# A change to a kernel

A Trainium2 kernel in raw Bass. Each change is traced through the code before it is run; then its result is given, and at the end why.

## The inputs

From the reference program:

~~~python
kernel_name = 'mk_vit_tower_cls_d1_tok_img256_r4_dd69ae'
~~~

The reference program's inputs, by name, type and shape:

~~~text
x: float32 [16, 3, 64, 64]
cls_tok: float32 [1, 1, 64]
L0_tok_ln1_g: float32 [192]
L0_tok_ln1_b: float32 [192]
L0_tok_W1: float32 [192, 64]
L0_tok_b1: float32 [64]
L0_tok_ln2_g: float32 [64]
L0_tok_ln2_b: float32 [64]
L0_tok_Wp1: float32 [64, 64]
L0_tok_bp1: float32 [64]
L0_tok_lnp_g: float32 [64]
L0_tok_lnp_b: float32 [64]
L0_tok_Wp2: float32 [64, 64]
L0_tok_bp2: float32 [64]
L0_attn_Wq: float32 [64, 64]
L0_attn_Wk: float32 [64, 64]
L0_attn_Wv: float32 [64, 64]
L0_attn_bias_table: float32 [1023, 8]
L0_attn_ln_gamma: float32 [64]
L0_attn_ln_beta: float32 [64]
L0_ffn_attention_mask: float32 [8, 1, 1, 1024]
L0_ffn_wr: float32 [64, 1]
L0_ffn_br: float32 [1]
L0_ffn_w1: float32 [64, 256]
L0_ffn_b1: float32 [256]
L0_ffn_w2: float32 [256, 64]
L0_ffn_b2: float32 [64]
~~~

## The kernel

This version passes the check below. Parts that the changes do not touch are left out, as marked.

~~~python
from contextlib import ExitStack
import numpy as np
import concourse.bass as bass
from concourse import mybir
F32 = mybir.dt.float32
BF16 = mybir.dt.bfloat16
I32 = mybir.dt.int32
ALU = mybir.AluOpType
ACT = mybir.ActivationFunctionType
AX = mybir.AxisListType.X
B, J, E, H, D = 16, 64, 64, 8, 8
NP = B // 2
S = 3 * J + 1
PF = 192
PK = PF // 2
NT = 8
HID = 256
U = S + 2 * J
KEEP = int(0.5 * S) - 1
ROUNDS = (KEEP + 7) // 8
SPARE = 8 * ROUNDS - KEEP
TAKEN = -3.0e38
G = 4
GC = 2 * S
BT = (5, 3, 6, 2)
CB = (5, 3, 6, 2)
RB = (4, 7, 1, 0)
UB = ((5, 7), (3, 1), (6, 0))
WB = 4
FB = (2, 4)
MB = (0, 6, 2, 4)
PAIRS = 2 * G
SLOTS = 4
KB, QB, VB = (4, 4), (2, 5), (1, 0)
NC = NP // 2
HG = H // 2
SB, TB = ((2, 3), (6, 7)), 4
PVB = (1, 0, 1, 0)
TABLE = [(0, 0), (1, 0), (0, 1), (1, 1)]
TURN_BANK = {(0, 0): 6, (0, 1): 7, (1, 0): 5, (1, 1): 3}
LN_EXP = "natural_log_exp_and_others"
EPS = 1e-5
CONST = [("cent", 128), ("same_head", 128), ("headmask", HG), ("half", 2)]
TOKW = [("wp1", 64), ("wp2", 64), ("b1", 1), ("bp1", 1), ("bp2", 1), ("cls", 1), ("g2", 1), ("b2", 1),
        ("g3", 1), ("b3", 1), ("a_gamma", 1), ("a_beta", 1), ("ffn_b2", 1)]
ATTW = [("wp2_bd", 128), ("wq_bd", 128), ("wk_bd", 128), ("wv_bd", 128), ("wv", 64), ("wv_pair", 128)]
FFNW = [("ffn_w1", 256), ("ffn_w2", 128), ("ffn_b1", 2), ("wr_rows", NP * 32)]
def columns(fields):
    at, out = 0, {}
    for name, n in fields:
        out[name] = (at, at + n)
        at += n
    return out, at
def row_of(p):
    return 32 * (p % 4) + 2 * (p // 4)
def bc(ap, axis, n):
    shape = list(ap.shape)
    return ap.unsqueeze(axis).broadcast_to(shape[:axis] + [n] + shape[axis:])
def build(nc, patches_tm, w1_pack, identity, const, tokw, attw, ffnw, toeplitz, table_cls,
          vx_start, br, out):
    with ExitStack() as ctx:
        def sb(name, *shape, dtype=F32):
            return ctx.enter_context(nc.sbuf_tensor(name, list(shape), dtype))
        def sem(name):
            return ctx.enter_context(nc.semaphore(name))
        banks = ctx.enter_context(nc.psum_tensor("bank", [128, 8, 512], F32))
# ... lines 67 to 78 left out
        def view(tile, fields, name):
            a, b = columns(fields)[0][name]
            return tile[:, a:b]
        ident, cent, half = idn[:, :], view(cst, CONST, "cent"), view(cst, CONST, "half")
        w1 = w1p[:, 0:2 * E].rearrange("p (c f) -> p c f", c=2)
        warm = sb("warm", 128, 512, dtype=BF16)
        eps = sb("eps", 128, 1)
        inv_pf = sb("inv_pf", PK, PK)
        one = sb("one", 128, 1)
        same = sb("same", 128, 128)
        same_image = same[:, :]
        gw = sb("gw", PK, 2, E)
        gwc = sb("gwc", PK, 2, E)
        gws = sb("gws", PK, 2)
        gwf = sb("gwf", PK, 2, E)
        raw = sb("raw", 128, 2)
        ccol = sb("ccol", 128, 4)
        neg_g3 = sb("neg_g3", 128, 1)
        neg_b3 = sb("neg_b3", 128, 1)
        cap = sb("cap", 128, 1)
        wg = sb("wg", 128, E)
        wgs = sb("wgs", 128, 1)
        wg_bd = sb("wg_bd", 128, 128)
        wp2s = sb("wp2s", 128, 1)
        wp2c_bd = sb("wp2c_bd", 128, 128)
        st = sb("st", 128, NT, 6)
        st_d = sb("st_d", 128, NT)
        st_s = sb("st_s", 128, NT)
        st_q = sb("st_q", 128, NT)
        st_v = sb("st_v", 128, NT)
        lnv = sb("lnv", 128, NT)
        rs1 = sb("rs1", 128, NT)
        us = sb("us", 128, 512)
        ys = sb("ys", 128, 512)
        sq = sb("sq", 128, 512)
        rt = sb("rt", 128, 512)
        y2 = sb("y2", 128, 512)
        zn = sb("zn", 128, 512)
        zk = sb("zk", 128, 512)
        zp = sb("zp", 128, 512)
        sg = sb("sg", 128, 512)
        h1T = sb("h1T", 128, 512)
        hbias = sb("hbias", 128, 1)
        hb = sb("hb", 128, NP, J + 1)
        xT = sb("xT", 128, NP, J)
        xTm = sb("xTm", 128, NP, J)
        csq = sb("csq", 128, 1)
        rsc = sb("rsc", 128, 1)
        xclsT = sb("xclsT", 128, 1)
        qcls = sb("qcls", 128, 1)
        neg_kcls = sb("neg_kcls", 128, 1)
        vcls = sb("vcls", 128, E)
        qcls_m = sb("qcls_m", 128, 128)
        kT = sb("kT", 128, NP * J)
        qT = sb("qT", 128, NP, J)
        k_h = sb("k_h", 128, NP, HG, J)
        vT = sb("vT", 128, NP, J)
        vx = sb("vx", 128, NP, 4, 4, D + 1)
        mx0 = sb("mx0", 128, NC, 2, 8)
        mx = sb("mx", 128, NC, 2, 8)
        e_in = sb("e_in", 128, 2, 8, J)
        e = sb("e", 128, 2, 8 * J)
        eT = sb("eT", 128, 2, 4, 128)
        ec = sb("ec", 128, NC, 2, 8)
        den = sb("den", 128, NC, 16)
        rden = sb("rden", 128, NC, 16)
        o = sb("o", 128, NC, 2 * J)
        pvT = sb("pvT", 128, NP, J)
        cq_m0 = sb("cq_m0", 128, NP)
        cq_m = sb("cq_m", 128, NP)
        cq_in = sb("cq_in", 128, NP, J)
        cq_e = sb("cq_e", 128, NP, J)
        cq_c = sb("cq_c", 128, NP)
        cq_s = sb("cq_s", 128, NP)
        cq_den = sb("cq_den", 128, NP)
        cq_r = sb("cq_r", 128, NP)
        cq_v = sb("cq_v", 128, NP, J)
        cq_n = sb("cq_n", 128, NP)
        cq_o = sb("cq_o", 128, NP)
        rT = sb("rT", 128, 4, S)
        cfac0 = sb("cfac0", 128, 2, H)
        cfac = sb("cfac", 128, 2, H)
        cterm = sb("cterm", 128, 2, H, D)
        tb = sb("tb", 128, 2, B, E)
        zz = sb("zz", 128, G, 2, S)
        zq = sb("zq", 128, G, GC)
        rstd = sb("rstd", 128, G, GC)
        zr = sb("zr", 128, G, 2, S)
        h2 = sb("h2", 128, G, 2, S)
        x2 = sb("x2", 128, G, GC)
        xh = sb("xh", 128, G, GC)
        gl = sb("gl", 128, 2 * SLOTS, GC)
        wts = sb("wts", 128, S + SPARE)
        cur = sb("cur", 128, 2, S + SPARE)
        top8 = sb("top8", 128, ROUNDS, 8)
        mw = sb("mw", 128, S)
        yb = zz[:, :, :, :].rearrange("p g a q -> p g (a q)")
        yw = zr[:, :, :, :].rearrange("p g a q -> p g (a q)")
        res = zq
        names = """
            in_w1 in_tokw in_tm0 in_tm1 turned_psum pfm_ready in_ident in_const in_attw in_toep in_ffnw in_br
            set_pool in_vx gw_ready colmean_ready gwc_ready gwf_ready wg_ready wg_bd_ready wp2s_ready
            wp2c_ready raw0_psum raw0_ready c0_psum c0_ready c23_psum c23_ready raw1_psum raw1_ready
            c1_psum c1_ready neg_ready cap_ready csq_ready csv_psum rsc_ready xclsT_ready cls_psum
            cls_qkv qm_ready hbias_ready hbc_ready st_ready st_d_ready st_v_ready ln_done rs1_ready
            u_psum us_ready r1_psum ys_ready sq2_ready var2_psum rs2_ready y2_ready z_psum sq3_ready
            var3_psum rs3_ready zn_ready zk_ready zp_ready e1_ready l1_ready sig_ready h1_ready h_psum
            sq4_ready var4_psum rs4_ready xT_ready hf_psum hb_ready
            fold_psum rT_ready xTm_ready kT_ready kh0_ready kh1_ready rsum_psum cfac_ready
            cterm_ready tb0_ready tb_ready k_psum q_psum q0_ready q1_ready
            ein_ready eT_psum e_ready tb_psum pv_psum eT_ready ec_ready
            pvT_ready o_ready pvT_psum den_ready v_psum vx_ready vx2_ready vt_psum vT_ready cq_psum cq_mx cq_in_ready cq_e_ready
            cq_s_ready cq_v_ready cq_den_ready cq_n_ready cq_r_ready cq_o_ready s_psum mx0_ready
            mx_ready rden_ready bT_psum zz_ready zc_psum hc_psum zq_ready hq_ready
            zvar_psum hvar_psum zrs_ready hrs_ready zr_ready h2_ready x2_ready xh_ready wts_psum
            wts_ready top_ready rep_ready mw_ready mwb_psum
            f1_psum gl_ready f2_psum yb_ready yw_ready res01_ready res23_ready out_done
        """.split()
        s = {n: sem(n) for n in names}
        block = ctx.enter_context(nc.Block())
        @block.sync
        def _(sp):
            sp.dma_start(w1p[:, :], w1_pack).then_inc(s["in_w1"], 16)
            sp.dma_start(ptm[:, 0:2, :], patches_tm[:, 0:2, :]).then_inc(s["in_tm0"], 16)
            sp.dma_start(ptm[:, 4:6, :], patches_tm[:, 4:6, :]).then_inc(s["in_tm1"], 16)
            sp.wait_ge(s["in_tm0"], 32)
            sp.wait_ge(s["in_tm1"], 32)
            sp.dma_start(atw[:, :], attw).then_inc(s["in_attw"], 16)
            sp.dma_start(toep[:, :, :], toeplitz).then_inc(s["in_toep"], 16)
            sp.dma_start(tcls[:, :, :], table_cls).then_inc(s["in_toep"], 16)
            sp.dma_start(cst[:, :], const).then_inc(s["in_const"], 16)
            sp.dma_start(vx[:, :, :, :, :].rearrange("p a b t c -> p (a b t c)"), vx_start).then_inc(s["in_vx"], 16)
            sp.dma_start(ffw[:, :], ffnw).then_inc(s["in_ffnw"], 16)
            sp.dma_start(br_col[:, :], br.unsqueeze(0).broadcast_to([128, 1])).then_inc(s["in_br"], 16)
            for g in range(G):
                if g < 3:
                    sp.wait_ge(s["res01_ready"], g + 1)
                if g > 1:
                    sp.wait_ge(s["res23_ready"], g - 1)
                sp.dma_start(out[:, g, :], res[:, g, :]).then_inc(s["out_done"], 16)
            sp.wait_ge(s["out_done"], 16 * G)
        @block.gpsimd
        def _(pool):
            pool.memset(warm[:, :], 1.0).then_inc(s["set_pool"], 1)
            pool.memset(inv_pf[:, :], 1.0 / PF).then_inc(s["set_pool"], 1)
            pool.memset(eps[:, :], EPS).then_inc(s["set_pool"], 1)
            pool.memset(one[:, :], 1.0).then_inc(s["set_pool"], 1)
            pool.memset(same[:, :], 0.0).then_inc(s["set_pool"], 1)
            pool.memset(wg_bd[:, :], 0.0).then_inc(s["set_pool"], 1)
            pool.memset(wp2c_bd[:, :], 0.0).then_inc(s["set_pool"], 1)
            pool.memset(wts[:, S:], -TAKEN).then_inc(s["set_pool"], 1)
            pool.wait_ge(s["set_pool"], 8)
            for i in range(2):
                r = slice(64 * i, 64 * i + 64)
                pool.memset(same[r, r], 1.0).then_inc(s["set_pool"], 1)
            pool.wait_ge(s["xclsT_ready"], 1)
            def relative_tokens(a):
                pool.wait_ge(s["xT_ready"], a + 1)
                pool.tensor_scalar(xTm[:, 4 * a:4 * a + 4, :], xT[:, 4 * a:4 * a + 4, :], xclsT[:, 0:1], None,
                                   ALU.subtract).then_inc(s["xTm_ready"], 1)
            relative_tokens(0)
            pool.wait_ge(s["cfac_ready"], 2)
            pool.wait_ge(s["cls_qkv"], 3)
            for t, n in ((0, 128), (1, J + 1)):
                pool.tensor_tensor(cterm[0:n, t, :, :], vcls[0:n, :].rearrange("p (h d) -> p h d", h=H),
                                   bc(cfac[0:n, t, :], 2, D), ALU.mult).then_inc(s["cterm_ready"], 1)
            relative_tokens(1)
            pool.wait_ge(s["kT_ready"], 2)
            for h in (0, 1):
                pool.tensor_scalar(k_h[:, 4:8, h, :], kT[:, 256:512].rearrange("p (a j) -> p a j", a=4),
                                   view(cst, CONST, "headmask")[:, h:h + 1], None, ALU.mult)\
                    .then_inc(s["kh1_ready"], 1)
            pool.wait_ge(s["cterm_ready"], 2)
            for n, (t, g) in enumerate(TABLE):
                rows_t = 128 if t == 0 else J + 1
                if n == 2:
                    pool.wait_ge(s["cq_e_ready"], 2)
                    pool.wait_ge(s["vT_ready"], 1)
                    pool.tensor_tensor(cq_v[:, :, :], cq_e[:, :, :], vT[:, :, :], ALU.mult)\
                        .then_inc(s["cq_v_ready"], 1)
                pool.wait_ge(s["tb0_ready"], n + 1)
                pool.tensor_tensor(
                    tb[0:rows_t, t, :, 32 * g:32 * g + 32], tb[0:rows_t, t, :, 32 * g:32 * g + 32],
                    bc(cterm[0:rows_t, t, 4 * g:4 * g + 4].rearrange("p h d -> p (h d)"), 1, B), ALU.add)\
                    .then_inc(s["tb_ready"], 1)
            for g in range(G):
                pool.wait_ge(s["x2_ready"], g + 1)
                pool.tensor_tensor(xh[:, g, :], x2[:, g, :], h2[:, g].rearrange("p a q -> p (a q)"),
                                   ALU.add).then_inc(s["xh_ready"], 1)
            pool.wait_ge(s["xh_ready"], 2)
            for g in range(2):
                pool.wait_ge(s["yw_ready"], g + 1)
                pool.tensor_tensor(res[:, g, :], yw[:, g, :], xh[:, g, :], ALU.add).then_inc(s["res01_ready"], 1)
            pool.wait_ge(s["xh_ready"], 3)
            pool.wait_ge(s["yw_ready"], 3)
            pool.tensor_tensor(res[:, 2, 0:S], yw[:, 2, 0:S], xh[:, 2, 0:S], ALU.add).then_inc(s["res01_ready"], 1)
        @block.scalar
        def _(act):
            act.dma_start(idn[:, :], identity).then_inc(s["in_ident"], 16)
            act.dma_start(ptm[:, 2:4, :], patches_tm[:, 2:4, :]).then_inc(s["in_tm0"], 16)
            act.dma_start(tkw[:, :], tokw).then_inc(s["in_tokw"], 16)
            act.dma_start(ptm[:, 6:8, :], patches_tm[:, 6:8, :]).then_inc(s["in_tm1"], 16)
            act.preload_act_table_set(LN_EXP)
            lns = [0]
            cols = (slice(0, 256), slice(256, 512))
            def inverse_std(dst, mid, src, scale, done):
                act.activation(mid, src, ACT.Ln, bias=eps[:, :], scale=scale).then_inc(s["ln_done"], 1)
                lns[0] += 1
                act.wait_ge(s["ln_done"], lns[0])
                return act.activation(dst, mid, ACT.Exp, scale=-0.5).then_inc(s[done], 1)
            act.wait_ge(s["set_pool"], 4)
            def patches_out(a, c):
                act.wait_ge(s["turned_psum"], (1, 2, 4, 3)[2 * a + c])
                act.activation(pfm[:, a, c].rearrange("p t n -> p (t n)"), bank[TURN_BANK[a, c]][0:PK, :], ACT.Copy)\
                    .then_inc(s["pfm_ready"], 1)
            def patch_std(a):
                act.wait_ge(s["st_v_ready"], a + 1)
                inverse_std(rs1[:, 4 * a:4 * a + 4], lnv[:, 4 * a:4 * a + 4], st_v[:, 4 * a:4 * a + 4], 1.0 / PF,
                            "rs1_ready")
            def square2(a):
                act.wait_ge(s["ys_ready"], a + 1)
                act.wait_ge(s["c0_ready"], 1)
                act.activation(sq[:, cols[a]], ys[:, cols[a]], ACT.Square, bias=ccol[:, 0:1])\
                    .then_inc(s["sq2_ready"], 1)
            def square3(a):
                act.wait_ge(s["z_psum"], a + 1)
                act.wait_ge(s["c1_ready"], 1)
                act.activation(sq[:, cols[a]], bank[2 + a][:, 0:256], ACT.Square, bias=ccol[:, 1:2])\
                    .then_inc(s["sq3_ready"], 1)
            def square4(a):
                act.wait_ge(s["h_psum"], a + 1)
                act.activation(sq[:, cols[a]], bank[4 + a][:, 0:256], ACT.Square, bias=ccol[:, 2:3])\
                    .then_inc(s["sq4_ready"], 1)
            def std2(a):
                act.wait_ge(s["var2_psum"], a + 1)
                inverse_std(rt[:, cols[a]], rt[:, cols[a]], bank[2 + a][:, 0:256], 1.0 / E, "rs2_ready")
            def std3(a):
                act.wait_ge(s["var3_psum"], a + 1)
                inverse_std(rt[:, cols[a]], rt[:, cols[a]], bank[4 + a][:, 0:256], 1.0 / E, "rs3_ready")
            def std4(a):
                act.wait_ge(s["var4_psum"], a + 1)
                inverse_std(rt[:, cols[a]], rt[:, cols[a]], bank[2 - 2 * a][:, 0:256], 1.0 / E,
                            "rs4_ready")
            def sigmoid_exp(a):
                act.wait_ge(s["zk_ready"], a + 1)
                act.wait_ge(s["neg_ready"], 2)
                act.activation(sg[:, cols[a]], zk[:, cols[a]], ACT.Exp, bias=neg_b3[:, :]).then_inc(s["e1_ready"], 1)
            def sigmoid_ln(a):
                act.wait_ge(s["e1_ready"], a + 1)
                act.activation(sg[:, cols[a]], sg[:, cols[a]], ACT.Ln, bias=one[:, :]).then_inc(s["l1_ready"], 1)
            def sigmoid_end(a):
                act.wait_ge(s["l1_ready"], a + 1)
                act.activation(sg[:, cols[a]], sg[:, cols[a]], ACT.Exp, scale=-1.0).then_inc(s["sig_ready"], 1)
# ... lines 332 to 357 left out
            def keys(a):
                act.wait_ge(s["k_psum"], a + 1)
                act.wait_ge(s["cls_qkv"], 2)
                act.activation(kT[:, 256 * a:256 * a + 256], bank[KB[a]][:, 0:256], ACT.Identity, bias=neg_kcls[:, :])\
                    .then_inc(s["kT_ready"], 1)
            def queries():
                act.wait_ge(s["q_psum"], 2)
                act.activation(qT[:, 4:8, :].rearrange("p a j -> p (a j)"), bank[QB[1]][:, 0:256],
                               ACT.Copy, scale=E ** -0.5).then_inc(s["q1_ready"], 1)
# ... lines 367 to 374 left out
            def values_out(a):
                act.wait_ge(s["v_psum"], a + 1)
                act.wait_ge(s["in_vx"], 16)
                act.activation(vx[0:64, 4 * a:4 * a + 4, :, 0::2, 0:D].rearrange("p a b t d -> p (a b) t d"),
                               bank[VB[a]][0:64, 0:256].rearrange("p (a t d) -> p a t d", t=2, d=D), ACT.Copy)\
                    .then_inc(s["vx_ready"], 1)
            def exps(c, g):
                act.wait_ge(s["ein_ready"], 2 * c + g + 1)
                if c:
                    act.wait_ge(s["eT_psum"], 2 * c + g - 1)
                act.activation(e[:, g, :], e_in[:, g].rearrange("p h k -> p (h k)"), ACT.Exp)\
                    .then_inc(s["e_ready"], 1)
            def table_out(n):
                t, g = TABLE[n]
                rows_t = 128 if t == 0 else J + 1
                act.wait_ge(s["tb_psum"], n + 1)
                act.activation(tb[0:rows_t, t, :, 32 * g:32 * g + 32],
                               bank[5][0:rows_t, :].rearrange("p (a f) -> p a f", a=B), ACT.Copy)\
                    .then_inc(s["tb0_ready"], 1)
            def weights_out(c, g):
                act.wait_ge(s["eT_psum"], 2 * c + g + 1)
                if c:
                    act.wait_ge(s["pv_psum"], c)
                t = bank[SB[1][1] if (c, g) == (NC - 1, 1) else TB]
                act.activation(eT[:, g].rearrange("p a n -> p (a n)"), t[:, :], ACT.Copy)\
                    .then_inc(s["eT_ready"], 1)
            def class_key_exp(c):
                act.wait_ge(s["mx_ready"], c + 1)
                act.activation(ec[:, c].rearrange("p i (g h) -> p i g h", g=2),
                               mx[:, c].rearrange("p g (i h) -> p i g h", i=2), ACT.Exp, scale=-1.0)\
                    .then_inc(s["ec_ready"], 1)
            def softmax_part_out(c):
                act.wait_ge(s["pvT_psum"], c + 1)
                act.activation(pvT[:, 2 * c:2 * c + 2, :],
                               bank[PVB[c]][:, 256:256 + 2 * J].rearrange("p (a j) -> p a j", a=2), ACT.Copy)\
                    .then_inc(s["pvT_ready"], 1)
            def residual_rows_out():
                act.wait_ge(s["hf_psum"], 1)
                act.wait_ge(s["hbias_ready"], 1)
                act.activation(hb[:, :, 0:J], bank[7][:, :].rearrange("p (a j) -> p a j", a=NP), ACT.Identity,
                               bias=hbias[:, :]).then_inc(s["hb_ready"], 1)
            def values_rows_out():
                act.wait_ge(s["vt_psum"], 1)
                act.activation(vT[:, :, :], bank[1][:, :].rearrange("p (a j) -> p a j", a=NP), ACT.Copy)\
                    .then_inc(s["vT_ready"], 1)
            def class_query_exp():
                act.wait_ge(s["cq_in_ready"], 1)
                act.activation(cq_e[:, :, :], cq_in[:, :, :], ACT.Exp).then_inc(s["cq_e_ready"], 1)
                act.activation(cq_c[:, :], cq_m[:, :], ACT.Exp, scale=-1.0).then_inc(s["cq_e_ready"], 1)
# ... lines 424 to 461 left out
            def squares(name, g):
                act.wait_ge(s["zc_psum" if name == "z" else "hc_psum"], g + 1)
                act.activation(zq[:, g, :], bank[CB[g]][:, 0:GC], ACT.Square)\
                    .then_inc(s["zq_ready" if name == "z" else "hq_ready"], 1)
            def inverse_stds(name, g):
                act.wait_ge(s["zvar_psum" if name == "z" else "hvar_psum"], g + 1)
                inverse_std(rstd[:, g, :], rstd[:, g, :], bank[RB[g]][:, 0:GC], 1.0 / E,
                            "zrs_ready" if name == "z" else "hrs_ready")
# ... lines 470 to 489 left out
            def ffn_out(g):
                act.wait_ge(s["f2_psum"], 2 * g + 2)
                act.activation(yb[:, g, :], bank[FB[g % 2]][:, 0:GC], ACT.Identity, bias=view(tkw, TOKW, "ffn_b2"))\
                    .then_inc(s["yb_ready"], 1)
# ... lines 494 to 504 left out
        def _(dve):
            dve.wait_ge(s["in_w1"], 16)
            for c in range(2):
                dve.tensor_scalar(gw[:, c, :], w1[:, c, :], w1p[:, 2 * E + c:2 * E + c + 1], None, ALU.mult)\
                    .then_inc(s["gw_ready"], 1)
            dve.wait_ge(s["colmean_ready"], 1)
            dve.tensor_tensor(gwc[:, :, :], gw[:, :, :], bc(bank[0][0:PK, 0:E], 1, 2), ALU.subtract)\
                .then_inc(s["gwc_ready"], 1)
            dve.wait_ge(s["gwc_ready"], 1)
            dve.tensor_reduce(gws[:, :], gwc[:, :, :], AX, ALU.add).then_inc(s["gwc_ready"], 1)
            dve.wait_ge(s["gwc_ready"], 2)
            dve.scalar_tensor_tensor(gwf[:, :, :], bc(gws[:, :], 2, E), -1.0 / E, gwc[:, :, :],
# ... lines 517 to 519 left out
            def second_weights():
                dve.wait_ge(s["in_tokw"], 16)
                dve.tensor_scalar(wg[:, :], view(tkw, TOKW, "wp1"), view(tkw, TOKW, "g2"), None, ALU.mult, ALU.add,
                                  accum_out=wgs[:, :]).then_inc(s["wg_ready"], 1)
            def second_weights_diagonal():
                dve.wait_ge(s["wg_ready"], 1)
                dve.wait_ge(s["set_pool"], 6)
                for i in range(2):
                    r = slice(64 * i, 64 * i + 64)
                    dve.scalar_tensor_tensor(wg_bd[r, r], wgs[r, :].broadcast_to([64, E]), -1.0 / E, wg[r, :],
                                             ALU.mult, ALU.add).then_inc(s["wg_bd_ready"], 1)
            def third_weights():
                dve.tensor_reduce(wp2s[:, :], view(tkw, TOKW, "wp2"), AX, ALU.add).then_inc(s["wp2s_ready"], 1)
                dve.wait_ge(s["wp2s_ready"], 1)
                dve.wait_ge(s["set_pool"], 8)
                for i in range(2):
                    r = slice(64 * i, 64 * i + 64)
# ... lines 537 to 539 left out
            def first_shift_sum():
                dve.wait_ge(s["in_tokw"], 16)
                dve.wait_ge(s["raw0_psum"], 1)
                dve.tensor_tensor(raw[:, 0:1], bank[1][:, 0:1], view(tkw, TOKW, "b1"), ALU.add)\
                    .then_inc(s["raw0_ready"], 1)
            def first_shift():
                dve.wait_ge(s["c0_psum"], 1)
                dve.wait_ge(s["raw0_ready"], 1)
                dve.scalar_tensor_tensor(ccol[:, 0:1], bank[1][:, 4:5], -1.0 / E, raw[:, 0:1], ALU.mult, ALU.add)\
                    .then_inc(s["c0_ready"], 1)
            def second_shift_sum():
                dve.wait_ge(s["raw1_psum"], 1)
                dve.tensor_tensor(raw[:, 1:2], bank[1][:, 8:9], view(tkw, TOKW, "bp1"), ALU.add)\
                    .then_inc(s["raw1_ready"], 1)
            def second_shift():
                dve.wait_ge(s["c1_psum"], 1)
                dve.wait_ge(s["raw1_ready"], 1)
                dve.scalar_tensor_tensor(ccol[:, 1:2], bank[1][:, 5:6], -1.0 / E, raw[:, 1:2], ALU.mult, ALU.add)\
                    .then_inc(s["c1_ready"], 1)
            def third_shift():
                a0 = columns(TOKW)[0]["bp2"][0]
                dve.wait_ge(s["c23_psum"], 1)
                dve.scalar_tensor_tensor(ccol[:, 2:4], bank[0][:, 64:66], -1.0 / E, tkw[:, a0:a0 + 2],
                                         ALU.mult, ALU.add).then_inc(s["c23_ready"], 1)
            def small_columns():
                dve.tensor_scalar(neg_g3[:, :], view(tkw, TOKW, "g3"), -1.0, None, ALU.mult).then_inc(s["neg_ready"], 1)
                dve.tensor_scalar(neg_b3[:, :], b3, -1.0, None, ALU.mult).then_inc(s["neg_ready"], 1)
                dve.tensor_scalar(cap[:, :], b3, 60.0, None, ALU.add).then_inc(s["cap_ready"], 1)
                dve.tensor_tensor(hbias[:, :], view(tkw, TOKW, "bp2"), view(tkw, TOKW, "a_beta"), ALU.add)\
                    .then_inc(s["hbias_ready"], 1)
                dve.tensor_scalar(hb[:, :, J], view(tkw, TOKW, "cls").broadcast_to([128, NP]),
                                  view(tkw, TOKW, "a_beta"), None, ALU.add).then_inc(s["hbc_ready"], 1)
            def first_out(a):
                dve.wait_ge(s["u_psum"], a + 1)
                dve.tensor_copy(us[:, cols[a]], bank[2 + a][:, 0:256]).then_inc(s["us_ready"], 1)
            def patch_stats_load(a):
                dve.wait_ge(s["in_tm0" if a == 0 else "in_tm1"], 32)
                for t in range(4 * a, 4 * a + 4):
                    dve.bn_stats(st[:, t, :], ptm[:, t, :]).then_inc(s["st_ready"], 1)
# ... lines 579 to 588 left out
            def scaled(a):
                dve.wait_ge(s["us_ready"], a + 1)
                dve.wait_ge(s["r1_psum"], a + 1)
                dve.tensor_tensor(ys[:, cols[a]], us[:, cols[a]], bank[4 + a][:, 0:256], ALU.mult)\
                    .then_inc(s["ys_ready"], 1)
            def normal2(a):
                dve.wait_ge(s["rs2_ready"], a + 1)
                dve.scalar_tensor_tensor(y2[:, cols[a]], ys[:, cols[a]], ccol[:, 0:1], rt[:, cols[a]],
                                         ALU.add, ALU.mult).then_inc(s["y2_ready"], 1)
# ... lines 598 to 606 left out
            def silu(a):
                dve.wait_ge(s["zp_ready"], a + 1)
                dve.wait_ge(s["sig_ready"], a + 1)
                dve.tensor_tensor(h1T[:, cols[a]], zp[:, cols[a]], sg[:, cols[a]], ALU.mult)\
                    .then_inc(s["h1_ready"], 1)
            def normal4(a):
                dve.wait_ge(s["rs4_ready"], a + 1)
                dve.scalar_tensor_tensor(xT[:, 4 * a:4 * a + 4, :].rearrange("p a j -> p (a j)"),
                                         bank[4 + a][:, 0:256], ccol[:, 2:3], rt[:, cols[a]],
                                         ALU.add, ALU.mult).then_inc(s["xT_ready"], 1)
            def fold_out(i):
                dve.wait_ge(s["fold_psum"], 2 - i)
                src = bank[6 + i][:, 0:2 * S].rearrange("p (b q) -> p b q", b=2)
                dve.tensor_copy(rT[:, 2 * i:2 * i + 2, :], src).then_inc(s["rT_ready"], 1)
# ... lines 621 to 636 left out
            normal2(0)
            second_shift()
            normal2(1)
            dve.wait_ge(s["rsc_ready"], 1)
            dve.tensor_tensor(xclsT[:, :], ccol[:, 3:4], rsc[:, :], ALU.mult).then_inc(s["xclsT_ready"], 1)
            dve.wait_ge(s["neg_ready"], 1)
            dve.wait_ge(s["cap_ready"], 1)
            normal3(0)
            dve.wait_ge(s["cls_psum"], 1)
            dve.tensor_scalar(qcls[:, :], bank[1][:, 16:17], E ** -0.5, None, ALU.mult).then_inc(s["cls_qkv"], 1)
            dve.tensor_scalar(neg_kcls[:, :], bank[1][:, 17:18], -1.0, None, ALU.mult).then_inc(s["cls_qkv"], 1)
            dve.tensor_copy(vcls[:, :], bank[1][:, 64:128]).then_inc(s["cls_qkv"], 1)
            normal3(1)
            silu(0)
            fold_out(1)
            fold_out(0)
            silu(1)
            dve.wait_ge(s["in_const"], 16)
            dve.wait_ge(s["cls_qkv"], 2)
            dve.tensor_scalar(qcls_m[:, :], view(cst, CONST, "same_head"), qcls[:, :], None, ALU.mult)\
                .then_inc(s["qm_ready"], 1)
            normal4(0)
            def queries():
                dve.wait_ge(s["q_psum"], 1)
                dve.tensor_scalar(qT[:, 0:4, :].rearrange("p a j -> p (a j)"), bank[QB[0]][:, 0:256],
                                  E ** -0.5, None, ALU.mult).then_inc(s["q0_ready"], 1)
            def head_keys(h):
                dve.wait_ge(s["kT_ready"], 1)
                dve.tensor_scalar(k_h[:, 0:4, h, :], kT[:, 0:256].rearrange("p (a j) -> p a j", a=4),
                                  view(cst, CONST, "headmask")[:, h:h + 1], None, ALU.mult).then_inc(s["kh0_ready"], 1)
            def class_query():
                dve.wait_ge(s["cq_psum"], 1)
                dve.tensor_reduce(cq_m0[:, :], bank[0][:, :].rearrange("p (a j) -> p a j", a=NP), AX, ALU.max)\
                    .then_inc(s["cq_mx"], 1)
                dve.wait_ge(s["cq_mx"], 1)
                dve.tensor_scalar(cq_m[:, :], cq_m0[:, :], 0.0, None, ALU.max).then_inc(s["cq_mx"], 1)
                dve.wait_ge(s["cq_mx"], 2)
                dve.tensor_tensor(cq_in[:, :, :], bank[0][:, :].rearrange("p (a j) -> p a j", a=NP),
                                  bc(cq_m[:, :], 2, J), ALU.subtract).then_inc(s["cq_in_ready"], 1)
            def class_query_sums():
                dve.wait_ge(s["cq_e_ready"], 2)
                dve.tensor_reduce(cq_s[:, :], cq_e[:, :, :], AX, ALU.add).then_inc(s["cq_s_ready"], 1)
                dve.wait_ge(s["cq_s_ready"], 1)
                dve.scalar_tensor_tensor(cq_den[:, :], cq_c[:, :], 1.0 / 3.0, cq_s[:, :], ALU.mult, ALU.add)\
                    .then_inc(s["cq_den_ready"], 1)
                dve.wait_ge(s["cq_den_ready"], 1)
                dve.reciprocal(cq_r[:, :], cq_den[:, :]).then_inc(s["cq_r_ready"], 1)
            def class_query_end():
                dve.wait_ge(s["cq_v_ready"], 1)
                dve.tensor_reduce(cq_n[:, :], cq_v[:, :, :], AX, ALU.add).then_inc(s["cq_n_ready"], 1)
                dve.wait_ge(s["cq_r_ready"], 1)
                dve.wait_ge(s["cq_n_ready"], 1)
                dve.tensor_tensor(cq_o[:, :], cq_n[:, :], cq_r[:, :], ALU.mult).then_inc(s["cq_o_ready"], 1)
            def softmax_in(c):
                sc = [banks[:, SB[g][0]:SB[g][0] + 2, 0:256].rearrange("p i (h k) -> p i h k", k=J)
                      for g in range(2)]
                dve.wait_ge(s["s_psum"], c + 1)
                for g in range(2):
                    dve.tensor_reduce(mx0[:, c, g, :].rearrange("p (i h) -> p i h", i=2), sc[g], AX, ALU.max).then_inc(s["mx0_ready"], 1)
                dve.wait_ge(s["mx0_ready"], 2 * c + 2)
                dve.tensor_scalar(mx[:, c], mx0[:, c], 0.0, None, ALU.max).then_inc(s["mx_ready"], 1)
                dve.wait_ge(s["mx_ready"], c + 1)
                for g in range(2):
                    if c:
                        dve.wait_ge(s["e_ready"], 2 * c + g - 1)
                    dve.tensor_tensor(e_in[:, g].rearrange("p (i h) k -> p i h k", i=2), sc[g],
                                      bc(mx[:, c, g, :].rearrange("p (i h) -> p i h", i=2), 3, J), ALU.subtract)\
                        .then_inc(s["ein_ready"], 1)
            def normalise(c):
                pv = bank[PVB[c]][:, 0:144].rearrange("p (n d) -> p n d", d=D + 1)
                dve.wait_ge(s["pv_psum"], c + 1)
                dve.wait_ge(s["ec_ready"], c + 1)
                dve.scalar_tensor_tensor(den[:, c, :], ec[:, c].rearrange("p i h -> p (i h)"), 1.0 / 3.0, pv[:, :, D],
                                         ALU.mult, ALU.add).then_inc(s["den_ready"], 1)
                dve.wait_ge(s["den_ready"], c + 1)
                dve.reciprocal(rden[:, c, :], den[:, c, :]).then_inc(s["rden_ready"], 1)
                dve.wait_ge(s["rden_ready"], c + 1)
                dve.tensor_tensor(o[:, c, :].rearrange("p (n d) -> p n d", d=D), pv[:, :, 0:D],
                                  bc(rden[:, c, :], 2, D), ALU.mult).then_inc(s["o_ready"], 1)
            def values_out(a):
                dve.wait_ge(s["v_psum"], a + 1)
                dve.wait_ge(s["in_vx"], 16)
                dve.tensor_copy(vx[64:128, 4 * a:4 * a + 4, :, 1::2, 0:D].rearrange("p a b t d -> p (a b) t d"),
                                bank[VB[a]][64:128, 0:256].rearrange("p (a t d) -> p a t d", t=2, d=D))\
                    .then_inc(s["vx2_ready"], 1)
            dve.wait_ge(s["rsum_psum"], 1)
            dve.wait_ge(s["in_toep"], 32)
            for t, n in ((0, 128), (1, J + 1)):
                dve.scalar_tensor_tensor(cfac[0:n, t, :], bank[1][0:n, 32 + 8 * t:40 + 8 * t], 1.0,
                                         tcls[0:n, t, :], ALU.add, ALU.add).then_inc(s["cfac_ready"], 1)
            head_keys(0)
            head_keys(1)
            queries()
            values_out(0)
            normal4(1)
            softmax_in(0)
            values_out(1)
            softmax_in(1)
            class_query()
            softmax_in(2)
            normalise(0)
            softmax_in(3)
            normalise(1)
            class_query_sums()
            class_query_end()
            def add_parts(g):
                dve.wait_ge(s["pvT_ready"], g + 1)
                dve.wait_ge(s["bT_psum"], g + 1)
                src = bank[BT[g]][:, 0:GC].rearrange("p (a q) -> p a q", a=2)
                for a in range(2):
                    dve.tensor_tensor(zz[:, g, a, 1:S].rearrange("p (c j) -> p c j", c=3),
                                      src[:, a, 1:S].rearrange("p (c j) -> p c j", c=3),
                                      bc(pvT[:, 2 * g + a, :], 1, 3), ALU.add).then_inc(s["zz_ready"], 1)
                dve.tensor_tensor(zz[:, g, :, 0], src[:, :, 0], cq_o[:, 2 * g:2 * g + 2], ALU.add)\
                    .then_inc(s["zz_ready"], 1)
            dve.wait_ge(s["cq_o_ready"], 1)
            add_parts(0)
            add_parts(1)
            normalise(2)
# ... lines 756 to 772 left out
            def norm(g):
                dve.wait_ge(s["hrs_ready"], g + 1)
                dve.tensor_tensor(x2[:, g, :], bank[CB[g]][:, 0:GC], rstd[:, g, :], ALU.mult)\
                    .then_inc(s["x2_ready"], 1)
# ... lines 777 to 779 left out
            residual(3)
            norm(0)
            norm(1)
            norm(2)
            norm(3)
            dve.wait_ge(s["wts_psum"], 1)
            dve.wait_ge(s["in_br"], 16)
            dve.tensor_scalar(wts[:, 0:S], bank[WB][:, 0:S], br_col[:, :], None, ALU.add)\
                .then_inc(s["wts_ready"], 1)
            dve.wait_ge(s["wts_ready"], 1)
            for r in range(ROUNDS):
                src = wts[:, :] if r == 0 else cur[:, r % 2, :]
                dve.max(top8[:, r, :], src).then_inc(s["top_ready"], 1)
                dve.wait_ge(s["top_ready"], r + 1)
                dve.match_replace(cur[:, (r + 1) % 2, :], top8[:, r, :], src, TAKEN).then_inc(s["rep_ready"], 1)
                dve.wait_ge(s["rep_ready"], r + 1)
            chosen = cur[:, ROUNDS % 2, :]
            dve.scalar_tensor_tensor(mw[:, :], chosen[:, 0:S], TAKEN, wts[:, 0:S], ALU.is_equal, ALU.mult)\
                .then_inc(s["mw_ready"], 1)
            for g in range(G):
                dve.wait_ge(s["yb_ready"], g + 1)
                dve.wait_ge(s["mwb_psum"], g + 1)
                dve.tensor_tensor(zr[:, g, :, :], zz[:, g, :, :], banks[:, MB[g]:MB[g] + 2, 0:S], ALU.mult)\
                    .then_inc(s["yw_ready"], 1)
            dve.wait_ge(s["xh_ready"], G)
            dve.wait_ge(s["yw_ready"], 3)
            dve.tensor_tensor(res[:, 2, S:GC], yw[:, 2, S:GC], xh[:, 2, S:GC], ALU.add).then_inc(s["res23_ready"], 1)
            dve.wait_ge(s["yw_ready"], 4)
            dve.tensor_tensor(res[:, 3, :], yw[:, 3, :], xh[:, 3, :], ALU.add).then_inc(s["res23_ready"], 1)
        @block.tensor
        def _(pe):
            pe.wait_ge(s["set_pool"], 1)
            def keep_busy(free, n):
                for _ in range(n):
                    pe.matmul(bank[free][:, :], warm[:, 0:128], warm[:, :], start=True, stop=True)
            def turn_patches(a, c):
                pe.wait_ge(s["in_tm0" if a == 0 else "in_tm1"], 32)
                pe.wait_ge(s["in_ident"], 16)
                for t in range(2):
                    for i in range(2):
                        last = pe.transpose(bank[TURN_BANK[a, c]][0:PK, 256 * t + 128 * i:256 * t + 128 * i + 128],
                                            ptm[:, 4 * a + 2 * i + t, PK * c:PK * c + PK], ident)
                last.then_inc(s["turned_psum"], 1)
            def patch_mean():
                pe.wait_ge(s["set_pool"], 2)
                pe.wait_ge(s["gw_ready"], 2)
                for c in range(2):
                    last = pe.matmul(bank[0][0:PK, 0:E], inv_pf[:, :], gw[:, c, :], start=(c == 0), stop=(c == 1))
                last.then_inc(s["colmean_ready"], 1)
            def first_shift_raw():
                for t in range(2):
                    for c in range(2):
                        last = pe.matmul(bank[1][64 * t:64 * t + 64, 0:1], w1[:, c, :],
                                         w1p[:, 2 * E + 2 + c:2 * E + 3 + c], start=(c == 0), stop=(c == 1))
                last.then_inc(s["raw0_psum"], 1)
            def class_means():
                a0 = columns(TOKW)[0]["bp2"][0]
                pe.wait_ge(s["in_tokw"], 16)
                pe.wait_ge(s["set_pool"], 10)
                pe.wait_ge(s["gwc_ready"], 1)
                pe.matmul(bank[0][:, 64:66], same_image, tkw[:, a0:a0 + 2], start=True, stop=True)\
                    .then_inc(s["c23_psum"], 1)
            def first_shift_mean():
                pe.wait_ge(s["set_pool"], 10)
                pe.wait_ge(s["raw0_ready"], 1)
                pe.matmul(bank[1][:, 4:5], same_image, raw[:, 0:1], start=True, stop=True).then_inc(s["c0_psum"], 1)
            def second_shift_raw():
                pe.wait_ge(s["c0_ready"], 1)
                for t in range(2):
                    r = slice(64 * t, 64 * t + 64)
                    last = pe.matmul(bank[1][r, 8:9], view(tkw, TOKW, "wp1")[r, :], view(tkw, TOKW, "b2")[r, :],
                                     start=True, stop=True)
                last.then_inc(s["raw1_psum"], 1)
            def second_shift_mean():
                pe.wait_ge(s["raw1_ready"], 1)
                pe.wait_ge(s["c0_ready"], 1)
                pe.matmul(bank[1][:, 5:6], same_image, raw[:, 1:2], start=True, stop=True).then_inc(s["c1_psum"], 1)
            def class_variance():
                pe.wait_ge(s["csq_ready"], 1)
                pe.matmul(bank[0][:, 8:9], same_image, csq[:, :], start=True, stop=True).then_inc(s["csv_psum"], 1)
            def class_projections():
                pe.wait_ge(s["xclsT_ready"], 1)
                pe.wait_ge(s["c1_ready"], 1)
                pe.wait_ge(s["in_attw"], 16)
                for i, w in enumerate(("wq_bd", "wk_bd")):
                    pe.matmul(bank[1][:, 16 + i:17 + i], view(atw, ATTW, w), xclsT[:, :], start=True, stop=True)
                pe.matmul(bank[1][:, 64:128], xclsT[0:64, :].broadcast_to([64, 128]),
                          view(atw, ATTW, "wv")[0:64, :], start=True, stop=True).then_inc(s["cls_psum"], 1)
            def class_sums(t, bs):
                n = (128, J + 1)[t]
                pe.wait_ge(s["cls_qkv"], 3)
                pe.wait_ge(s["rT_ready"], 2 if 0 in bs else 1)
                pe.wait_ge(s["in_const"], 16)
                for b in bs:
                    last = pe.matmul(bank[1][0:n, 32 + 8 * t + 2 * b:34 + 8 * t + 2 * b], rT[:, b, 128 * t:128 * t + n],
                                     half, start=True, stop=True)
                if t:
                    last.then_inc(s["rsum_psum"], 1)
            def project1(a, c):
                pe.wait_ge(s["pfm_ready"], (1, 2, 4, 3)[2 * a + c])
                for t in range(2):
                    last = pe.matmul(bank[2 + a][64 * t:64 * t + 64, 0:256], gwf[:, c, :], pfm[:, a, c, t, :],
                                     start=(c == a), stop=(c != a))
                if c != a:
                    last.then_inc(s["u_psum"], 1)
            def spread1(a):
                pe.wait_ge(s["rs1_ready"], a + 1)
                for i in range(2):
                    for t in range(2):
                        k = 4 * a + 2 * i + t
                        last = pe.matmul(bank[4 + a][64 * t:64 * t + 64, 128 * i:128 * i + 128],
                                         rs1[:, k:k + 1].broadcast_to([128, 64]), ident, start=True, stop=True)
                last.then_inc(s["r1_psum"], 1)
            def variance2(a):
                pe.wait_ge(s["us_ready"], a + 1)
                pe.wait_ge(s["sq2_ready"], a + 1)
                pe.matmul(bank[2 + a][:, 0:256], same_image, sq[:, 256 * a:256 * a + 256], start=True, stop=True)\
                    .then_inc(s["var2_psum"], 1)
            def project2(a):
                pe.wait_ge(s["wg_bd_ready"], 2)
                pe.wait_ge(s["y2_ready"], a + 1)
                pe.matmul(bank[2 + a][:, 0:256], wg_bd[:, :], y2[:, 256 * a:256 * a + 256], start=True, stop=True)\
                    .then_inc(s["z_psum"], 1)
            def variance3(a):
                pe.wait_ge(s["ys_ready"], a + 1)
                pe.wait_ge(s["sq3_ready"], a + 1)
                pe.matmul(bank[4 + a][:, 0:256], same_image, sq[:, 256 * a:256 * a + 256], start=True, stop=True)\
                    .then_inc(s["var3_psum"], 1)
            def project3(a):
                pe.wait_ge(s["wp2c_ready"], 2)
                pe.wait_ge(s["h1_ready"], a + 1)
                pe.matmul(bank[4 + a][:, 0:256], wp2c_bd[:, :], h1T[:, 256 * a:256 * a + 256], start=True, stop=True)\
                    .then_inc(s["h_psum"], 1)
# ... lines 913 to 929 left out
            def queries(a):
                pe.wait_ge(s["xT_ready"], a + 1)
                pe.matmul(bank[QB[a]][:, 0:256], view(atw, ATTW, "wq_bd"),
                          xT[:, 4 * a:4 * a + 4, :].rearrange("p a j -> p (a j)"), start=True, stop=True)\
                    .then_inc(s["q_psum"], 1)
# ... lines 935 to 1004 left out
            def values_rows():
                pe.wait_ge(s["xTm_ready"], 2)
                pe.wait_ge(s["vx_ready"], 1)
                pe.wait_ge(s["vx2_ready"], 1)
                pe.matmul(bank[1][:, :], view(atw, ATTW, "wv_bd"), xTm[:, :, :].rearrange("p a j -> p (a j)"),
                          start=True, stop=True).then_inc(s["vt_psum"], 1)
# ... lines 1011 to 1035 left out
            def turn(c, g):
                pe.wait_ge(s["e_ready"], 2 * c + g + 1)
                t = bank[TB]
                if (c, g) == (0, 0):
                    pe.wait_ge(s["kT_ready"], 2)
                elif (c, g) == (NC - 1, 1):
                    t = bank[SB[1][1]]
                    pe.wait_ge(s["ein_ready"], 2 * NC)
                else:
                    pe.wait_ge(s["eT_ready"], 2 * c + g)
# ... lines 1046 to 1070 left out
            def softmax_turn(c):
                pe.wait_ge(s["o_ready"], c + 1)
                pe.transpose(bank[PVB[c]][:, 256:384], o[:, c, :], ident).then_inc(s["pvT_psum"], 1)
# ... lines 1074 to 1160 left out
            softmax_turn(3)
            variance("z", 0)
            centre("z", 2)
            variance("z", 1)
            centre("z", 3)
            variance("z", 2)
            centre("h", 0)
            variance("z", 3)
            centre("h", 1)
            variance("h", 0)
            centre("h", 2)
            variance("h", 1)
            centre("h", 3)
            variance("h", 2)
            def up(m):
                g, c = m // 2, m % 2
                if m < 3:
                    pe.wait_ge(s["hrs_ready"], 2 + m)
                    pe.wait_ge(s["x2_ready"], 1 + m)
                else:
                    pe.wait_ge(s["x2_ready"], g + 1)
                    pe.wait_ge(s["gl_ready"], 2 * (m - 2))
                for t in range(2):
                    r = slice(64 * t, 64 * t + 64)
                    last = pe.matmul(bank[UB[m % 3][t]][:, 0:GC],
                                     view(ffw, FFNW, "ffn_w1")[r, 128 * c:128 * c + 128], x2[r, g, :],
                                     start=True, stop=True)
                last.then_inc(s["f1_psum"], 1)
            def down(m):
                g, c = m // 2, m % 2
                pe.wait_ge(s["gl_ready"], 2 * m + 2)
                if m == 0:
                    pe.wait_ge(s["x2_ready"], 4)
                elif m == 2:
                    pe.wait_ge(s["wts_ready"], 1)
                elif c == 0:
                    pe.wait_ge(s["yb_ready"], g - 1)
                for t in range(2):
                    last = pe.matmul(bank[FB[g % 2]][64 * t:64 * t + 64, 0:GC],
                                     view(ffw, FFNW, "ffn_w2")[:, 64 * c:64 * c + 64],
                                     gl[:, 2 * (m % SLOTS) + t, :], start=(c == 0), stop=(c == 1))
                last.then_inc(s["f2_psum"], 1)
            def route(g):
                pe.wait_ge(s["x2_ready"], g + 1)
                for p in (2 * g, 2 * g + 1):
                    r = slice(32 * (p % 4), 32 * (p % 4) + 32)
                    last = pe.matmul(bank[WB][r, 0:S], view(ffw, FFNW, "wr_rows")[:, 32 * p:32 * p + 32],
                                     x2[:, g, S * (p % 2):S * (p % 2) + S], start=(p < 4), stop=(p >= 4))
                return last
            pe.wait_ge(s["in_ffnw"], 16)
            route(0)
            variance("h", 3)
            route(1)
            up(0)
            route(2)
            route(3).then_inc(s["wts_psum"], 1)
            up(1)
            up(2)
            down(0)
            up(3)
            down(1)
            up(4)
            down(2)
            up(5)
            down(3)
            up(6)
            down(4)
            up(7)
            down(5)
            down(6)
            down(7)
            pe.wait_ge(s["mw_ready"], 1)
            for g in range(G):
                if g == 0:
                    pe.wait_ge(s["gl_ready"], 4 * G)
                elif g > 1:
                    pe.wait_ge(s["yb_ready"], g + 1)
                for a in range(2):
                    strip = 32 * ((2 * g + a) % 4)
                    for t in range(2):
                        r = row_of(2 * g + a) + t
                        last = pe.matmul(bank[MB[g] + a][64 * t:64 * t + 64, 0:S],
                                         ident[strip:strip + 32, r:r + 1].broadcast_to([32, 64]),
                                         mw[strip:strip + 32, :], start=True, stop=True)
                last.then_inc(s["mwb_psum"], 1)
def _lay_out(x, cls_tok, w):
    P = 8
    pt = x.reshape(4, 2, 2, 3, P, P, P, P)
    pt = pt.transpose(1, 4, 6, 0, 2, 5, 7, 3)
    ptm = np.ascontiguousarray(pt).reshape(128, NT, PF)
    col = lambda a: a.reshape(2, PK).T
    w1_pack = np.concatenate([w["L0_tok_W1"].reshape(2, PK, E).transpose(1, 0, 2).reshape(PK, 2 * E),
                              col(w["L0_tok_ln1_g"]), col(w["L0_tok_ln1_b"])], axis=1)
    twice = lambda a: np.concatenate([a.reshape(E, -1)] * 2, axis=0)
    def diag(a):
        out = np.zeros((128, 2 * a.shape[1]), np.float32)
        out[0:64, 0:a.shape[1]] = a
        out[64:128, a.shape[1]:] = a
        return out
    const = {"cent": np.kron(np.eye(2), np.eye(64) - 1.0 / 64),
             "same_head": np.kron(np.eye(16), np.ones((8, 8))),
             "headmask": np.tile(np.kron(np.eye(HG), np.ones((D, 1))), (4, 1)),
             "half": np.kron(np.eye(2), np.ones((64, 1)))}
    tokw = {"wp1": twice(w["L0_tok_Wp1"]), "wp2": twice(w["L0_tok_Wp2"]),
            "b1": twice(w["L0_tok_b1"]), "bp1": twice(w["L0_tok_bp1"]), "cls": twice(cls_tok.reshape(-1)), "g2": twice(w["L0_tok_ln2_g"]),
            "b2": twice(w["L0_tok_ln2_b"]), "g3": twice(w["L0_tok_lnp_g"]), "b3": twice(w["L0_tok_lnp_b"]),
            "bp2": twice(w["L0_tok_bp2"]), "a_gamma": twice(w["L0_attn_ln_gamma"]),
            "a_beta": twice(w["L0_attn_ln_beta"]), "ffn_b2": twice(w["L0_ffn_b2"])}
    wv_pair = np.zeros((2, E, 2, 4, 2, D), np.float32)
    for t in range(2):
        wv_pair[t, :, :, :, t, :] = w["L0_attn_Wv"].T.reshape(E, 4, 2, D).transpose(0, 2, 1, 3)
    wv_pair = wv_pair.reshape(128, 128)
    wr_rows = np.zeros((2, E, NP, 32), np.float32)
    for b in range(B):
        wr_rows[b % 2, :, b // 2, row_of(b // 2) % 32 + b % 2] = w["L0_ffn_wr"][:, 0]
    wr_rows = wr_rows.reshape(128, NP * 32)
    attw = {"wp2_bd": diag(w["L0_tok_Wp2"]), "wq_bd": diag(w["L0_attn_Wq"].T), "wk_bd": diag(w["L0_attn_Wk"].T),
            "wv_bd": diag(w["L0_attn_Wv"].T), "wv": twice(w["L0_attn_Wv"].T), "wv_pair": wv_pair}
    ffnw = {"ffn_w1": twice(w["L0_ffn_w1"]),
            "ffn_w2": w["L0_ffn_w2"].reshape(2, 128, E).transpose(1, 0, 2).reshape(128, 2 * E),
            "ffn_b1": w["L0_ffn_b1"].reshape(2, 128).T, "wr_rows": wr_rows}
    pack = lambda fields, d: np.concatenate([d[n] for n, _ in fields], axis=1).astype(np.float32)
    table = w["L0_attn_bias_table"]
    at = np.arange(U)[None, :] + (J - 1) - np.arange(J)[:, None]
    toep = table[at].reshape(J, U, 4, 2).transpose(3, 0, 2, 1).reshape(128, 4, U)
    tc = np.zeros((2, 128, H), np.float32)
# ... lines 1287 to 1295 left out
def kernel(**inputs):
# ... lines 1297 to 1301 left out
    args = {k: nc.dram_tensor(k, a.shape, F32, kind="ExternalInput").ap() for k, a in arrays.items()}
    out = nc.dram_tensor("out", (128, G, GC), F32, kind="ExternalOutput").ap()
# ... lines 1304 to 1307 left out
~~~

## The check

Each version is built for the chip and then run in the instruction-level simulator with its race detector on. The run must end, and the outputs must be finite and agree with the reference within bounds. A version can fail by a data race, a semaphore race, a deadlock, NaN or inf, wrong values, a read of memory that it has not written, or a refusal by the build. The simulator fills memory that was never written with NaN and refuses most reads of bytes that still belong to an earlier tile. The race detector takes semaphore waits and drains, with what follows from them, as order. Queue order serves between TensorE's matmuls and transposes, except in the row-tile case below; on another engine it does not order a compute instruction's write after an earlier compute instruction's read, whatever the distance. It also counts as data races, when nothing orders them, two engines on one PSUM bank and 32-partition quadrant, reads included; two matmuls from different row tiles of one tiling mode into one bank and quadrant; and two Pool instructions in which different Q7 cores both read or both write the same 16 partitions, the cores being counted from each operand's start partition. A wait on an engine's compute instruction covers its earlier compute instructions. Most reads of SBUF or PSUM bytes last written under another tensor's name are refused, padding included.

## Change 1, to the kernel above

~~~diff
--- before.py
+++ after.py
@@ -134,7 +134,7 @@
         k_h = sb("k_h", 128, NP, HG, J)
         vT = sb("vT", 128, NP, J)
         vx = sb("vx", 128, NP, 4, 4, D + 1)
-        mx0 = sb("mx0", 128, NC, 2, 8)
+        mx0 = sb("mx0", 128, NC, 2, 8, 2)
         mx = sb("mx", 128, NC, 2, 8)
         e_in = sb("e_in", 128, 2, 8, J)
         e = sb("e", 128, 2, 8 * J)
@@ -227,7 +227,8 @@
             pool.memset(wg_bd[:, :], 0.0).then_inc(s["set_pool"], 1)
             pool.memset(wp2c_bd[:, :], 0.0).then_inc(s["set_pool"], 1)
             pool.memset(wts[:, S:], -TAKEN).then_inc(s["set_pool"], 1)
-            pool.wait_ge(s["set_pool"], 8)
+            pool.memset(mx0[:, :, :, :, 1].rearrange("p c g h -> p (c g h)"), 0.0).then_inc(s["set_pool"], 1)
+            pool.wait_ge(s["set_pool"], 9)
             for i in range(2):
                 r = slice(64 * i, 64 * i + 64)
                 pool.memset(same[r, r], 1.0).then_inc(s["set_pool"], 1)
@@ -692,9 +693,10 @@
                       for g in range(2)]
                 dve.wait_ge(s["s_psum"], c + 1)
                 for g in range(2):
-                    dve.tensor_reduce(mx0[:, c, g, :].rearrange("p (i h) -> p i h", i=2), sc[g], AX, ALU.max).then_inc(s["mx0_ready"], 1)
+                    dve.tensor_reduce(mx0[:, c, g, :, 0].rearrange("p (i h) -> p i h", i=2), sc[g], AX, ALU.max).then_inc(s["mx0_ready"], 1)
                 dve.wait_ge(s["mx0_ready"], 2 * c + 2)
-                dve.tensor_scalar(mx[:, c], mx0[:, c], 0.0, None, ALU.max).then_inc(s["mx_ready"], 1)
+                dve.wait_ge(s["set_pool"], 9)
+                dve.tensor_reduce(mx[:, c], mx0[:, c], AX, ALU.max).then_inc(s["mx_ready"], 1)
                 dve.wait_ge(s["mx_ready"], c + 1)
                 for g in range(2):
                     if c:
@@ -835,12 +837,12 @@
             def class_means():
                 a0 = columns(TOKW)[0]["bp2"][0]
                 pe.wait_ge(s["in_tokw"], 16)
-                pe.wait_ge(s["set_pool"], 10)
+                pe.wait_ge(s["set_pool"], 11)
                 pe.wait_ge(s["gwc_ready"], 1)
                 pe.matmul(bank[0][:, 64:66], same_image, tkw[:, a0:a0 + 2], start=True, stop=True)\
                     .then_inc(s["c23_psum"], 1)
             def first_shift_mean():
-                pe.wait_ge(s["set_pool"], 10)
+                pe.wait_ge(s["set_pool"], 11)
                 pe.wait_ge(s["raw0_ready"], 1)
                 pe.matmul(bank[1][:, 4:5], same_image, raw[:, 0:1], start=True, stop=True).then_inc(s["c0_psum"], 1)
             def second_shift_raw():
@@ -1216,16 +1218,16 @@
             route(3).then_inc(s["wts_psum"], 1)
             up(1)
             up(2)
+            up(3)
             down(0)
-            up(3)
             down(1)
             up(4)
+            up(5)
             down(2)
-            up(5)
             down(3)
             up(6)
+            up(7)
             down(4)
-            up(7)
             down(5)
             down(6)
             down(7)
~~~

### Trace

1. The diff, hunk by hunk.
   - `mx0` grows from [128,4,2,8] to [128,4,2,8,2]: 64 more fp32 per partition, 256 bytes.
   - Pool gains a ninth memset, zeroing `mx0[..., 1]` and incrementing `set_pool`; its own wait goes from 8 to 9.
   - `softmax_in` writes the row maxima into `mx0[:, c, g, :, 0]`. It waits `set_pool` 9, and the clamp at 0 becomes a `tensor_reduce` max over the new last axis.
   - `class_means` and `first_shift_mean` wait `set_pool` 11 instead of 10.
   - On PE, `up(3)`, `up(5)` and `up(7)` each move ahead of one `down`: `down(0)`, `down(2)` and `down(4)`. Involved are banks 5, 7, 6, 0, 3, 1 (up) and 2, 4 (down), with `f1_psum`, `f2_psum` and `gl_ready`.

2. Space and the memset operand. The growth is 256 bytes and lines 67 to 78 are out, so no sum is formed. In `mx0[:, :, :, :, 1]` the steps of c, g, h are 32, 16, 2 elements with counts 4, 2, 8. Since 8*2 = 16 and 2*16 = 32, they merge into one dim of step 2 and count 64. It is an SBUF write of fp32 zeros from Pool, which the engine may make.

3. `set_pool` count. Memsets in order: warm 1, inv_pf 2, eps 3, one 4, same 5, wg_bd 6, wp2c_bd 7, wts tail 8, mx0 9; then the two `same[r, r]` blocks, 10 and 11. Does any printed waiter now mean something else?
   - PE waits 1 (warm) and 2 (inv_pf); ACT waits 4 (eps, one); DVE waits 6 (wg_bd) and 8 (wp2c_bd, wts tail). All of these come before the insertion and keep their meaning.
   - The two waits for the completed `same` became 11, which is 9 + 2.
   - Later users of `same_image` (among them `second_shift_mean`, `class_variance`, `variance2`, `variance3`) come after these on PE, or behind data such as `c0_ready` that passes through `first_shift_mean`. That chain is `c0_psum` → `first_shift` → `c0_ready` → `square2` → `sq2_ready`.
   - Only Pool increments the semaphore, so no second source can satisfy a wait early. The count closes.

4. Pool cores. `same[64:128, 64:128]` starts at partition 64, so by the detector's count its cores start again from there and differ from those that wrote the full-height memsets. The Trainium skill warns that consecutive Pool instructions are not a barrier between Q7 cores. Is the new memset left unordered before it? `pool.wait_ge(s["set_pool"], 9)` stands between, and value 9 needs all nine memsets. A wait left at 8 would have been weaker; it was raised.

5. Writes to `mx0`. For c = 0, g = 0 the output is `mx0[:, 0, 0, :, 0]`, 8 elements of step 2, split into i (step 8) and h (step 2), shape [128,2,4]. The input `sc[0]` is banks 2 and 3 as [128,2,4,64], reduced over the last axis to [128,2,4]. Shapes agree. The same holds for c = 3, g = 1, at offset 3*32 + 16 = 112, whose last element is 126, inside 128.
   Could this reduce collide with Pool's memset, should interleaved ranges count as overlapping? The `set_pool` 9 wait comes only after the reduces. However, DVE ran `first_shift` earlier behind `c0_psum`, and that matmul waited `set_pool` 11. `second_shift()`, printed before `softmax_in(0)`, also waits `c1_psum`, whose matmul needs `c0_ready`. The memset is therefore finished on any reading.

6. The clamp. Input `mx0[:, c]` is [128,2,8,2] and output `mx[:, c]` is [128,2,8]; reducing the last axis with max gives max(row maximum, 0), as the scalar form did. Two elements per group are both written: column 0 under `mx0_ready`, column 1 by the memset.
   - c = 0: `mx0_ready` 2 covers g = 0 and 1. c = 1: 4. c = 3: 8. The loop makes two increments per c, so these match.
   - The same-engine read after write is explicitly waited for, which the Trainium skill says the Vector drain alone does not supply.
   - `mx_ready` still gains one per c, so `class_key_exp` at c + 1 and the DVE wait are unchanged.
   - `mx0` and `mx` have a separate slice per c, so no reuse hazard arises. No other printed reader of `mx0` exists. A float32 max reduce from SBUF is an ordinary VectorE operation.

7. PE reorder: can it deadlock? The up waits for m ≥ 3 are `x2_ready` g + 1 and `gl_ready` 2*(m-2).
   - `up(3)`: `x2_ready` 2, `gl_ready` 2. `down(0)`, now behind it, needs `gl_ready` 2 and `x2_ready` 4.
   - `up(5)`: `gl_ready` 6, `x2_ready` 3. `down(2)` needs `gl_ready` 6 and `wts_ready` 1.
   - `up(7)`: `gl_ready` 10, `x2_ready` 4. `down(4)` needs `gl_ready` 10 and `yb_ready` 1.
   In each swap the `gl_ready` target is identical, so reaching it could never have depended on the down that was moved later; that down waited for it itself. The `x2_ready` counts come from DVE norms that finish before DVE waits on the feed-forward at all. The ACT lines that fill `gl` are out, but this argument does not need them. `down(1)` and `down(3)` keep their place behind the same ups. Is `yb_ready` 1 for `down(4)` still reachable? `ffn_out(0)` needs `f2_psum` 2, from `down(1)`, issued well before. No cycle.

8. PE reorder: banks. `up(3)` overwrites banks 5 and 7, last used by `up(0)` and read for m = 0; `gl_ready` 2 covers both t. `up(5)` overwrites 6 and 0 of `up(2)`; `gl_ready` 6 covers m = 0, 1, 2. `up(7)` overwrites 3 and 1 of `up(4)`; 10 covers m = 0 to 4.
   New neighbours: `up(2)`/`up(3)` use {6,0}/{5,7}; `up(4)`/`up(5)` {3,1}/{6,0}; `up(6)`/`up(7)` {5,7}/{3,1}. Inside one up, t = 0 and t = 1 are row tiles at 0 and 64 with different banks, and across adjacent ups the banks are disjoint. Two row tiles never meet in a bank.
   Downs use 2 and 4 with full 128-row operands, and their order among themselves is intact, so start/stop pairs in one bank are undisturbed.

9. Meaning of the counters after the swap. `f1_psum` still counts ups 0 to 7 in order and `f2_psum` still counts downs 0 to 7 in order, so a waiter for the m-th value sees the same matmul. A `gl` slot, m % 4, is freed by a down's `f2_psum`; delaying a down only delays that release. Step 7 shows the delay always ends.

10. Weighing. No fault was found. The riskiest new access is the DVE reduce reading the zero column of `mx0`; it is closed by `dve.wait_ge(s["set_pool"], 9)`, with the raised 11 on PE keeping `same` complete. The riskiest reorder, `up(7)` before `down(4)`, closes on equal `gl_ready` targets of 10. Residual doubt lies in the unprinted ACT lines. The forecast is a pass.

Verdict before the run: it passes the check (chance of passing: 94 in 100).

### Result

The version passed the check. It also gave the right result on a Trainium2 chip.

## Why change 1 passed

A near version failed with a data race:

~~~text
RaceCondition: Serialization hazard (Pool instruction with Q7 core 0 writing SBUF partitions 64-79 then Pool instruction with Q7 core 4 writing SBUF partitions 64-79): the earlier instruction is Pool instruction #14 and engine Pool is only synchronized with Pool instructions through #12 when the current instruction issues; two Q7 cores both reading, or both writing, the same 16 SBUF partitions at the same time can corrupt data and hang the Pool engine (seen on trn2 hardware). Make the Pool engine wait for the earlier instruction's completion before it issues the current one.
Earlier instruction:
[cut]
~~~

From that version to this one:

~~~diff
--- before.py
+++ after.py
@@ -228,9 +228,9 @@
             pool.memset(wp2c_bd[:, :], 0.0).then_inc(s["set_pool"], 1)
             pool.memset(wts[:, S:], -TAKEN).then_inc(s["set_pool"], 1)
-            pool.wait_ge(s["set_pool"], 8)
+            pool.memset(mx0[:, :, :, :, 1].rearrange("p c g h -> p (c g h)"), 0.0).then_inc(s["set_pool"], 1)
+            pool.wait_ge(s["set_pool"], 9)
             for i in range(2):
                 r = slice(64 * i, 64 * i + 64)
                 pool.memset(same[r, r], 1.0).then_inc(s["set_pool"], 1)
-            pool.memset(mx0[:, :, :, :, 1].rearrange("p c g h -> p (c g h)"), 0.0).then_inc(s["set_pool"], 1)
             pool.wait_ge(s["xclsT_ready"], 1)
             def relative_tokens(a):
@@ -696,5 +696,5 @@
                     dve.tensor_reduce(mx0[:, c, g, :, 0].rearrange("p (i h) -> p i h", i=2), sc[g], AX, ALU.max).then_inc(s["mx0_ready"], 1)
                 dve.wait_ge(s["mx0_ready"], 2 * c + 2)
-                dve.wait_ge(s["set_pool"], 11)
+                dve.wait_ge(s["set_pool"], 9)
                 dve.tensor_reduce(mx[:, c], mx0[:, c], AX, ALU.max).then_inc(s["mx_ready"], 1)
                 dve.wait_ge(s["mx_ready"], c + 1)
@@ -838,10 +838,10 @@
                 a0 = columns(TOKW)[0]["bp2"][0]
                 pe.wait_ge(s["in_tokw"], 16)
-                pe.wait_ge(s["set_pool"], 10)
+                pe.wait_ge(s["set_pool"], 11)
                 pe.wait_ge(s["gwc_ready"], 1)
                 pe.matmul(bank[0][:, 64:66], same_image, tkw[:, a0:a0 + 2], start=True, stop=True)\
                     .then_inc(s["c23_psum"], 1)
             def first_shift_mean():
-                pe.wait_ge(s["set_pool"], 10)
+                pe.wait_ge(s["set_pool"], 11)
                 pe.wait_ge(s["raw0_ready"], 1)
                 pe.matmul(bank[1][:, 4:5], same_image, raw[:, 0:1], start=True, stop=True).then_inc(s["c0_psum"], 1)
~~~

The easiest place to break was the position of the new Pool memset. `pool.memset(same[r, r], 1.0)` with `r` = 64 to 127 starts at partition 64, so by the start-partition count core 0 writes partitions 64-79. The `mx0` memset starts at partition 0, so there core 4 writes 64-79. Side by side with no wait, two different Q7 cores write the same 16 partitions. In this version the `mx0` memset stands before the `same` blocks, and `pool.wait_ge(s["set_pool"], 9)` needs all nine memsets before it finished first.

The near version put the `mx0` memset directly after the `same` loop, with no wait between. Its message names core 0 and then core 4 writing partitions 64-79: the second `same` block, then very likely that memset. It adds that Pool was "only synchronized with Pool instructions through #12". The rule comes from the message; the Trainium skill's GPSIMD page says consecutive Pool instructions are no barrier between the cores.

Moving the memset makes the `same` blocks increments 10 and 11, so both PE waits rise to 11. The zeros are ready at 9, which the DVE wait asks for. In the feed-forward, each swapped `up` and `down` pair waits for the same `gl_ready` value: 2, 6 and 10.

The trace in hindsight. Step 4 decided it: the start-partition count and the raised wait of 9, the kind of order whose lack the near version's message reports. Steps 3, 6, 7 and 8 recount correctly.

Step 5 is false in one place: "`first_shift` earlier behind `c0_psum`, and that matmul waited `set_pool` 11" holds, but "The `set_pool` 9 wait comes only after the reduces" is true for c = 0 only; from c = 1 on, the first pass's wait precedes them.

Steps 7 to 9 rest partly on left-out ACT lines that fill `gl`; step 7's equal targets avoid needing them. The run settles that doubt, and the chip result was right too.

To carry over. When a Pool memset is added beside one that starts at another partition, count the Q7 cores from each operand's start and, where different cores write the same 16 partitions, check that a Pool wait covering the earlier instruction, or an explicit drain, stands between them; then recount every later wait on the shared semaphore.
